# A change to a kernel

A Trainium2 kernel in Tile for eight cores. Each change is traced through the code before it is run; then its result is given, and at the end why.

## The inputs

From the reference program:

~~~python
kernel_name = 'mk_macaron_d1_jaxref_r8_9aa959'
~~~

The reference program's inputs, by name, type and shape, before any split over the cores:

~~~text
L0_attn_x: bfloat16 [8, 512, 128]
L0_attn_w_q: bfloat16 [128, 128]
L0_attn_w_k: bfloat16 [128, 32]
L0_attn_w_v: bfloat16 [128, 32]
L0_attn_w_o: bfloat16 [128, 128]
L0_ffn_ln1_w: bfloat16 [128]
L0_ffn_ln1_b: bfloat16 [128]
L0_ffn_w_qkv: bfloat16 [128, 384]
L0_ffn_w_proj: bfloat16 [128, 128]
L0_ffn_ln2_w: bfloat16 [128]
L0_ffn_ln2_b: bfloat16 [128]
L0_ffn_gate_w: bfloat16 [128, 8]
L0_ffn_gate_b: bfloat16 [8]
L0_ffn_w1: bfloat16 [8, 128, 512]
L0_ffn_w2: bfloat16 [8, 512, 128]
~~~

## The kernel

This version passes the check below.

~~~python
import numpy as np
from concourse import mybir, bass
from concourse.mybir import AluOpType as A, ActivationFunctionType as F
S, D, NT = 512, 128, 4
NE, HID = 8, 512
EPS = 1e-5
F32, F16, B16 = mybir.dt.float32, mybir.dt.float16, mybir.dt.bfloat16
SCALE = 1.0 / np.sqrt(8.0)
SHIFT = 50.0
NB, WB = 2, 3
RLO, RHI = 1e-30, 1e30
def input_shard_spec():
    return {"L0_attn_x": (("core_a", "core_b", "hbm"), None, None)}
def _consts():
    c = np.zeros((128, 132 + 1024), np.float32)
    c[:, :128] = np.eye(128)
    p = np.arange(128)
    for j in range(4):
        c[:, 128 + j] = (p % 32) // 8 == j
    pos = (4 * np.arange(128)[None, :] + np.arange(4)[:, None]).reshape(-1).astype(np.float64)
    inv = 1.0 / 10000.0 ** (np.arange(4) * 2.0 / 8)
    fr = pos[None, :] * inv[p % 4][:, None]
    c[:, 132:644] = np.cos(fr)
    c[:, 644:1156] = np.sin(fr)
    return c.astype(np.float16)
def kernel(tc, ins, outs):
    nc = tc.nc
    V, G, T, SC = nc.vector, nc.gpsimd, nc.tensor, nc.scalar
    PS = bass.MemoryType.PSUM
    ctab = nc.inline_tensor(_consts(), name="ctab")
    x_in = ins["L0_attn_x"]
    with tc.tile_pool(name="const", bufs=1) as cp, tc.tile_pool(name="work", bufs=3) as wp, \
         tc.tile_pool(name="pexp", bufs=20) as pp, tc.tile_pool(name="small", bufs=4) as sp, \
         tc.tile_pool(name="ps_s", bufs=NB, space=PS) as pss, \
         tc.tile_pool(name="ps_m", bufs=1, space=PS) as psm:
        Q1, Q2 = nc.sync, nc.scalar
        xb = cp.tile([128, NT, D], B16, name="xb")
        Q1.dma_start(out=xb[:], in_=x_in[0].rearrange("(p t) d -> p t d", t=NT))
        cst = cp.tile([128, 132], F16, name="cst")
        Q2.dma_start(out=cst[:], in_=ctab[:, 0:132])
        wqkv = cp.tile([128, 384], B16, name="wqkv")
        Q2.dma_start(out=wqkv[:], in_=ins["L0_ffn_w_qkv"][:, :])
        def col(q, name):
            t = cp.tile([128, 1], B16, name=name + "_c")
            q.dma_start(out=t[:], in_=ins[name][:].rearrange("(p o) -> p o", o=1))
            return t
        ln1w, ln1b = col(Q1, "L0_ffn_ln1_w"), col(Q1, "L0_ffn_ln1_b")
        ln2w, ln2b = col(Q1, "L0_ffn_ln2_w"), col(Q1, "L0_ffn_ln2_b")
        wproj = cp.tile([128, D], B16, name="wproj")
        Q1.dma_start(out=wproj[:], in_=ins["L0_ffn_w_proj"][:, :])
        gw = cp.tile([128, NE], B16, name="gw")
        Q1.dma_start(out=gw[:], in_=ins["L0_ffn_gate_w"][:, :])
        gb = cp.tile([1, NE], B16, name="gb")
        Q1.dma_start(out=gb[:], in_=ins["L0_ffn_gate_b"][:].rearrange("(o e) -> o e", o=1))
        w1 = cp.tile([128, NE, HID], B16, name="w1")
        w2 = cp.tile([128, NE, 4, D], B16, name="w2")
        Q1.dma_start(out=w1[:], in_=ins["L0_ffn_w1"].rearrange("e d h -> d e h"))
        Q1.dma_start(out=w2[:], in_=ins["L0_ffn_w2"].rearrange("e (p c) d -> p e c d", c=4))
        awq = cp.tile([128, 128], B16, name="awq")
        awk = cp.tile([128, 32], B16, name="awk")
        awv = cp.tile([128, 32], B16, name="awv")
        awo = cp.tile([128, 128], B16, name="awo")
        rope = cp.tile([128, 1024], F16, name="rope")
        Q1.dma_start(out=awq[:], in_=ins["L0_attn_w_q"][:, :])
        Q1.dma_start(out=awk[:], in_=ins["L0_attn_w_k"][:, :])
        Q1.dma_start(out=awv[:], in_=ins["L0_attn_w_v"][:, :])
        Q1.dma_start(out=awo[:], in_=ins["L0_attn_w_o"][:, :])
        Q1.dma_start(out=rope[:], in_=ctab[:, 132:1156])
        ident = cst[:, 0:128]
        maskj = cst[:, 128:132]
        cosT, sinT = rope[:, 0:512], rope[:, 512:1024]
        neghalf = cp.tile([128, 2], F32, name="neghalf")
        V.memset(neghalf[:], -0.5)
        zero16 = cp.tile([128, 512], F16, name="zero16")
        V.memset(zero16[:], 0.0)
        iota8 = cp.tile([128, NE], F32, name="iota8")
        for e in range(NE):
            V.memset(iota8[:, e : e + 1], float(e))
        m2 = [psm.tile([128, 512], F32, name=f"m{k}") for k in range(2)]
        for w_ in range(14):
            T.matmul(m2[1][:], lhsT=zero16[:, 0:128], rhs=zero16[:], start=True, stop=True)
        ones1 = cp.tile([1, 128], F16, name="ones1")
        V.memset(ones1[:], 1.0)
        ln1w32 = cp.tile([128, 1], F32, name="ln1w32")
        V.tensor_copy(out=ln1w32[:], in_=ln1w[:])
        ln2w32 = cp.tile([128, 1], F32, name="ln2w32")
        G.tensor_copy(out=ln2w32[:], in_=ln2w[:])
        ln2b32 = cp.tile([128, 1], F32, name="ln2b32")
        G.tensor_copy(out=ln2b32[:], in_=ln2b[:])
        wf = cp.tile([128, 384], F16, name="wf")
        V.tensor_scalar(out=wf[:], in0=wqkv[:], scalar1=ln1w32[:], scalar2=None, op0=A.mult)
        bqp = m2[0][:]
        T.matmul(bqp[:, 0:1], lhsT=wqkv[:, 0:128], rhs=ln1b[:], start=True, stop=True)
        T.matmul(bqp[:, 128:256], lhsT=ln1b[:].to_broadcast([128, 128]), rhs=wqkv[:, 256:384], start=True, stop=True)
        bq = cp.tile([128, 1], F32, name="bq")
        V.tensor_copy(out=bq[:], in_=bqp[:, 0:1])
        bv = cp.tile([128, 128], F32, name="bv")
        V.tensor_copy(out=bv[:], in_=bqp[:, 128:256])
        ob = cp.tile([128, NT, D], B16, name="ob")
        rcs = cp.tile([128, 3, NT, 16], F32, name="rcs")
        wk_r = cp.tile([128, 4, 4, 8], B16, name="wk_r")
        wqs = cp.tile([128, 16, 2, 4], B16, name="wqs")
        wks = cp.tile([128, 4, 4, 2, 4], B16, name="wks")
        kv4 = awk[:].rearrange("p (g c) -> p g c", g=4)
        for j in range(4):
            G.tensor_copy(out=wk_r[:, :, j, :], in_=kv4)
        q4 = awq[:].rearrange("p (h u c) -> p h u c", h=16, u=2)
        G.tensor_scalar(out=wqs[:, :, 0, :], in0=q4[:, :, 1, :], scalar1=-1.0, scalar2=0.0, op0=A.mult, op1=A.add)
        G.tensor_copy(out=wqs[:, :, 1, :], in_=q4[:, :, 0, :])
        k4 = awk[:].rearrange("p (g u c) -> p g u c", g=4, u=2)
        for j in range(4):
            G.tensor_scalar(out=wks[:, :, j, 0, :], in0=k4[:, :, 1, :], scalar1=-1.0, scalar2=0.0, op0=A.mult, op1=A.add)
            G.tensor_copy(out=wks[:, :, j, 1, :], in_=k4[:, :, 0, :])
        wk_r2 = wk_r[:].rearrange("p g j c -> p (g j c)")
        wqs2 = wqs[:].rearrange("p h u c -> p (h u c)")
        wks2 = wks[:].rearrange("p g j u c -> p (g j u c)")
        class Att:
            pass
        atts = []
        for i in range(3):
            a = Att()
            a.q = cp.tile([128, NT, 128], F16, name=f"q{i}")
            a.k = cp.tile([128, 4, NT, 128], F16, name=f"k{i}")
            a.nv = 4 if i == 1 else 16
            a.v = cp.tile([128, NT, a.nv, 10], F16, name=f"v{i}")
            G.memset(a.v[:].bitcast(F32)[:, :, :, 4:5], 0.0)
            G.memset(a.v[:, :, :, 8:9], 1.0)
            a.ffn = i != 1
            a.shift = SHIFT if a.ffn else 0.0
            a.res = {}
            a.idx = i
            atts.append(a)
        class Model:
            pe = act = dve = 0.0
            slots = [0.0, 0.0]
            sbuf = [0.0] * NB
            acc = [0.0, 0.0, 0.0]
            next_ps = None
            cal = []
            steal = False
            suffix = ""
            cols = {4: 4000}
            light = False
            pend = []
            cur = None
            lastg = 3
            nsb = 0
        M = Model()
        INF = 1e9
        TICK, T0, WARM = 3.413, 16.4, 3060
        def warm():
            return M.cols.get(int((M.pe + T0) / TICK) - 1, 0) >= WARM
        def pe_add(cost, cols, k=1.62):
            f = 1.0 if warm() else k
            n = int((M.pe + T0) / TICK)
            M.cols[n] = M.cols.get(n, 0) + cols
            M.pe += cost * f
            return cost * f
        def ring():
            k = M.nsb % NB
            M.nsb += 1
            t_, M.sbuf[k] = M.sbuf[k], INF
            return ("s", k, pss.tile([128, WB, 4, 128], F32, tag="s", name="ps"), t_)
        def alloc():
            k = min(range(2), key=lambda j: M.slots[j])
            if M.slots[k] > M.pe + 0.03 and M.steal:
                sl = M.next_ps or (ring() if M.sbuf[M.nsb % NB] <= M.pe + 0.03 else None)
                if sl is not None:
                    M.next_ps = None
                    return sl
            M.slots[k] = INF
            return ("m", k)
        def release(sl, at):
            (M.slots if sl[0] == "m" else M.sbuf)[sl[1]] = at
        def book(base, dur):
            at = base
            M.cal = [c for c in M.cal if c[1] > M.pe - 1.0]
            if dur > 0.0:
                for b0, b1 in M.cal:
                    if at + dur <= b0:
                        break
                    at = max(at, b1)
                M.cal = sorted(M.cal + [(at, at + dur)])
            return at
        class Chain:
            def __init__(self, gen, key, ready, prio):
                self.gen, self.key, self.ready, self.prio = gen, key, ready, prio
                self.need, self.kind, self.npe, self.n = 0, "pe", 0.3, 0
        def stats(src, double, w, k, mvs):
            st = sp.tile([128, 6], F32, tag="st")
            V.bn_stats(out=st[:], in_=src)
            V.bn_aggr(out=mvs, in_=st[:])
            V.tensor_scalar(out=w[:, k : k + 1], in0=mvs[:, 1:2], scalar1=EPS, scalar2=None, op0=A.add)
            if double:
                V.tensor_scalar(out=w[:, k + 1 : k + 2], in0=mvs[:, 1:2], scalar1=1.0 + EPS, scalar2=EPS * EPS, op0=A.mult, op1=A.add)
        def rsqrt(src, double):
            n = 2 if double else 1
            mv = sp.tile([128, 2], F32, tag="mv")
            w = sp.tile([128, 2], F32, tag="w")
            stats(src, double, w, 0, mv)
            rs = sp.tile([128, 2], F32, tag="rs")
            G.tensor_tensor(out=rs[:, 0:n], in0=w[:, 0:n], in1=neghalf[:, 0:n], op=A.pow)
            return mv[:], rs[:]
        def norm(src, mv, rs, k):
            xh = wp.tile([128, 128], F16, tag="xh", bufs=5)
            V.tensor_scalar(out=xh[:], in0=src, scalar1=mv[:, 0:1], scalar2=rs[:, k : k + 1], op0=A.subtract, op1=A.mult)
            return xh
        def mt(k, n=None):
            ap = m2[k[1]][:] if k[0] == "m" else k[2][:, 0].rearrange("p j q -> p (j q)")
            return ap if n is None else ap[:, 0 : n * 128].rearrange("p (a q) -> p a q", a=n)
        def evac(out, src, dur, scale=None, bias=None):
            if M.steal:
                SC.activation(out=out, in_=src, func=F.Identity, scale=1.0 if scale is None else scale, bias=0.0 if bias is None else bias)
                M.act = max(M.act, M.pe + 0.3) + dur
                return 0.0
            if scale is None and bias is None:
                V.tensor_copy(out=out, in_=src)
            elif scale is None:
                V.tensor_scalar(out=out, in0=src, scalar1=bias, scalar2=None, op0=A.add)
            else:
                V.tensor_scalar(out=out, in0=src, scalar1=scale, scalar2=bias, op0=A.mult, op1=A.add)
            return dur
        def trans(xh, k):
            pt = mt(k).bitcast(F16)
            T.transpose(pt[:, 0:128], xh[:], ident)
            return pt
        def qkv(a, t, src, mv, rs, head):
            xh = norm(src, mv, rs, 1 if a.ffn else 0)
            av = None
            if a.ffn:
                av = wp.tile([128, 128], F32, tag="av", bufs=5)
                G.tensor_scalar(out=av[:], in0=src, scalar1=mv[:, 0:1], scalar2=rs[:, 0:1], op0=A.subtract, op1=A.mult)
            a.res[t] = (src, av)
            yield head[0], head[1], head[2], head[3], 1, "pe", 0.15
            sl = alloc()
            pt = trans(xh, sl)
            xT = wp.tile([128, 128], F16, tag="xT")
            d_ = evac(xT[:], pt[:, 0:128], 0.2)
            yield 0.1, d_, 0.55, [sl], 1, "pe", 0.25
            sl = alloc()
            pq = mt(sl, 4)
            mk = maskj.unsqueeze(2).to_broadcast([128, 4, 128])
            if a.ffn:
                T.matmul(pq[:, 1], lhsT=wf[:, 128:256], rhs=xT[:], start=True, stop=True)
                T.matmul(pq[:, 0], lhsT=wf[:, 0:128], rhs=xT[:], start=True, stop=True)
                T.matmul(pq[:, 2], lhsT=xT[:], rhs=wf[:, 256:384], start=True, stop=True)
                if t == 0 and a.idx == 0:
                    SC.activation(out=a.q[:, t], in_=pq[:, 0], func=F.Identity, bias=bq[:], scale=1.0)
                else:
                    evac(a.q[:, t], pq[:, 0], 0.25, bias=bq[:])
                V.tensor_tensor(out=a.k[:, :, t], in0=pq[:, 1:2].to_broadcast([128, 4, 128]), in1=mk, op=A.mult)
                V.tensor_tensor(out=a.v[:, t, :, 0:8], in0=pq[:, 2].rearrange("p (h c) -> p h c", h=16), in1=bv[:].rearrange("p (h c) -> p h c", h=16), op=A.add)
                yield 0.3, 1.05, 1.2, [sl], 0, "end", 0
            else:
                cs = cosT[:, t * 128 : t * 128 + 128]
                sn = sinT[:, t * 128 : t * 128 + 128]
                kr = wp.tile([128, 128], F16, tag="kr")
                for n_, w_ in enumerate((awq[:], wqs2, wk_r2, wks2)):
                    T.matmul(pq[:, n_], lhsT=w_, rhs=xT[:], start=True, stop=True)
                c1 = wp.tile([128, 2, 128], F32, tag="c1")
                c2 = wp.tile([128, 2, 128], F32, tag="c2")
                p4 = pq.rearrange("p (a b) q -> p a b q", b=2)
                V.tensor_tensor(out=c1[:], in0=p4[:, :, 0], in1=cs.unsqueeze(1).to_broadcast([128, 2, 128]), op=A.mult)
                V.tensor_tensor(out=c2[:], in0=p4[:, :, 1], in1=sn.unsqueeze(1).to_broadcast([128, 2, 128]), op=A.mult)
                V.tensor_tensor(out=kr[:], in0=c1[:, 1], in1=c2[:, 1], op=A.add)
                V.tensor_tensor(out=a.q[:, t], in0=c1[:, 0], in1=c2[:, 0], op=A.add)
                V.tensor_tensor(out=a.k[:, :, t], in0=kr[:].unsqueeze(1).to_broadcast([128, 4, 128]), in1=mk, op=A.mult)
                yield 0.4, 1.4, 0.3, [sl], 1, "pe", 0.1
                sl = alloc()
                pv_ = mt(sl)[:, 0:32].rearrange("p (h c) -> p h c", h=4)
                T.matmul(mt(sl)[:, 0:32], lhsT=xT[:], rhs=awv[:], start=True, stop=True)
                V.tensor_copy(out=a.v[:, t, :, 0:8], in_=pv_)
                yield 0.05, 0.1, 1.6, [sl], 0, "end", 0
        def scores(a, units):
            sl = M.next_ps or ring()
            M.next_ps = None
            for j in range(4):
                for b, (t, kt, g) in enumerate(units):
                    T.matmul(sl[2][:, b, j], lhsT=a.k[32 * g : 32 * g + 32, j, kt], rhs=a.q[32 * g : 32 * g + 32, t], start=True, stop=True)
            return sl
        def expo(a, ps, n):
            pe = pp.tile([128, WB, 4, 128], B16, tag="pe")
            SC.activation(out=pe[:, 0:n], in_=ps[:, 0:n], func=F.Exp, bias=-a.shift, scale=SCALE)
            return pe
        def post(i, t):
            a = atts[i]
            src, av = a.res[t]
            sl = alloc()
            acc = mt(sl)[:, 0:144].rearrange("p (h c) -> p h c", h=16)
            for n_ in range(4):
                kt, pes, _ = done[i, t][n_]
                for h in range(16):
                    T.matmul(acc[:, h], lhsT=pes[h // 4][:, h % 4], rhs=a.v[:, kt, h if a.ffn else h // 4, 0:9],
                             start=n_ == 0 and h == 0, stop=n_ == 3 and h == 15, skip_group_check=True)
                M.light = True
                if n_ < 3:
                    yield 0.27, 0.0, ("at", done[i, t][n_ + 1][2]), [], 0, "pe", 0.3
            rc = rcs[:, i, t]
            V.reciprocal(out=rc, in_=acc[:, :, 8])
            y16 = wp.tile([128, 128], F16, tag="y16")
            V.tensor_tensor(out=y16[:].rearrange("p (h c) -> p h c", h=16), in0=acc[:, :, 0:8],
                            in1=rc.unsqueeze(2).to_broadcast([128, 16, 8]), op=A.mult)
            yield 0.3, 0.4, 0.95, [sl], 1, "pe", 0.15
            sl = alloc()
            py = trans(y16, sl)
            yT = wp.tile([128, 128], F16, tag="yT")
            d_ = evac(yT[:], py[:, 0:128], 0.2)
            yield 0.1, d_, 0.55, [sl], 1, "pe", 0.15
            sl = alloc()
            z = mt(sl)
            T.matmul(z[:, 0:128], lhsT=yT[:], rhs=(wproj if a.ffn else awo)[:], start=True, stop=True)
            rn = cp.tile([128, 128], F32, name=f"rn{i}_{t}{M.suffix}")
            last = [0.1, 1.0, 2.6, [sl]]
            if a.ffn:
                f = wp.tile([128, 128], F32, tag="f")
                V.tensor_tensor(out=f[:], in0=z[:, 0:128], in1=av[:], op=A.add)
                mv, rs = rsqrt(f[:], False)
                xh = norm(f[:], mv, rs, 0)
                hf_ = wp.tile([128, 128], F32, tag="hf")
                G.tensor_scalar(out=hf_[:], in0=f[:], scalar1=0.5, scalar2=0.0, op0=A.mult, op1=A.add)
                base = wp.tile([128, 128], F32, tag="base", bufs=4)
                G.tensor_tensor(out=base[:], in0=hf_[:], in1=src, op=A.add)
                yield 0.1, 0.9, 2.5, [sl], 1, "pe", 0.15
                sl = alloc()
                pt = trans(xh, sl)
                xg = wp.tile([128, 1, 128], F16, tag="xg", bufs=4)
                d_ = evac(xg[:, 0], pt[:, 0:128], 0.25, scale=ln2w32[:], bias=ln2b32[:])
                yield 0.1, d_, 0.65, [sl], 1, "pe", 0.15
                sl = alloc()
                pg = mt(sl)
                T.matmul(pg[:, 0:8], lhsT=xg[:, 0], rhs=gw[:], start=True, stop=False)
                T.matmul(pg[:, 0:8], lhsT=ones1[:], rhs=gb[:], start=False, stop=True)
                mx = sp.tile([128, 8], F32, tag="mx")
                ix = sp.tile([128, 8], mybir.dt.uint32, tag="ix")
                V.max(out=mx[:], in_=pg[:, 0:8])
                V.max_index(out=ix[:], in_max=mx[:], in_values=pg[:, 0:8])
                oh = sp.tile([128, 8], F16, tag="oh")
                V.tensor_tensor(out=oh[:], in0=iota8[:], in1=ix[:, 0:1].to_broadcast([128, 8]), op=A.is_equal)
                oq = sp.tile([128, 8], F32, tag="oq")
                G.tensor_scalar(out=oq[:], in0=oh[:], scalar1=0.25, scalar2=0.0, op0=A.mult, op1=A.add)
                yield 0.1, 0.3, 1.0, [sl], 1, "pe", 0.3
                xe = wp.tile([128, NE, 128], F16, tag="xe")
                for hf in range(2):
                    sl = alloc()
                    pm = mt(sl, 4)
                    for e in range(4):
                        T.matmul(pm[:, e], lhsT=oh[:, 4 * hf + e : 4 * hf + e + 1].to_broadcast([128, 128]), rhs=ident, start=True, stop=True)
                    V.tensor_tensor(out=xe[:, 4 * hf : 4 * hf + 4], in0=pm, in1=xg[:].to_broadcast([128, 4, 128]), op=A.mult)
                    yield 0.3, 0.6, 0.2 if hf == 0 else 1.0, [sl], 1, "pe", 0.28 if hf == 0 else 0.27
                hs = wp.tile([128, 4, 128], F16, tag="hs")
                h2 = wp.tile([128, 4, 128], F16, tag="h2")
                for c2_ in range(2):
                    sl = alloc()
                    ph = mt(sl, 2)
                    for cc_ in range(2):
                        c = 2 * c2_ + cc_
                        for e in range(NE):
                            T.matmul(ph[:, cc_], lhsT=w1[:, e, c::4], rhs=xe[:, e], start=e == 0, stop=e == NE - 1)
                            if e == 3 or (e == 7 and cc_ == 0):
                                yield 0.27, 0.0, 0.0, [], 0, "pe", 0.27
                    hs_, h2_ = hs[:, 2 * c2_ : 2 * c2_ + 2], h2[:, 2 * c2_ : 2 * c2_ + 2]
                    d_ = evac(hs_, ph, 0.33)
                    release(sl, M.pe + 1.0)
                    V.tensor_tensor(out=h2_, in0=hs_, in1=hs_, op=A.mult)
                    G.tensor_scalar(out=h2_, in0=h2_, scalar1=0.044715, scalar2=1.0, op0=A.mult, op1=A.add)
                    G.tensor_tensor(out=h2_, in0=h2_, in1=hs_, op=A.mult)
                    if c2_ == 0:
                        yield 0.27, 0.2 + d_, 0.0, [], 1, "pe", 0.27
                yield 0.27, 0.2 + d_, 2.1, [], 0, "act", 0.52
                th = wp.tile([128, 512], F16, tag="th")
                SC.activation(out=th[:], in_=h2[:].rearrange("p c q -> p (c q)"), func=F.Tanh, scale=0.7978845608028654)
                gl = wp.tile([128, 4, 128], F16, tag="gl")
                V.scalar_tensor_tensor(out=gl[:].rearrange("p c q -> p (c q)"), in0=th[:], scalar=1.0, in1=hs[:].rearrange("p c q -> p (c q)"), op0=A.add, op1=A.mult)
                yield 0.52, 0.6, 0.95, [], 1, "pe", 0.27
                ym = wp.tile([128, NE, 128], F16, tag="ym")
                for hf in range(2):
                    sl = alloc()
                    py2 = mt(sl, 4)
                    for c in range(4):
                        T.matmul(py2, lhsT=gl[:, c], rhs=w2[:, 4 * hf : 4 * hf + 4, c, :], start=c == 0, stop=c == 3)
                        if c < 3:
                            yield 0.27, 0.0, 0.0, [], 0, "pe", 0.27
                    V.tensor_tensor(out=ym[:, 4 * hf : 4 * hf + 4], in0=py2, in1=oq[:, 4 * hf : 4 * hf + 4].unsqueeze(2).to_broadcast([128, 4, 128]), op=A.mult)
                    yield 0.27, 0.6, 0.0 if hf == 0 else 1.0, [sl], 1, "pe", 0.27 if hf == 0 else 0.55
                sl = alloc()
                for e in range(NE):
                    T.matmul(mt(sl)[:, 0:128], lhsT=ident, rhs=ym[:, e], start=e == 0, stop=e == NE - 1)
                V.tensor_tensor(out=rn[:] if i < 2 else ob[:, t], in0=mt(sl)[:, 0:128], in1=base[:], op=A.add)
                last = [0.55, 0.8, 2.4, [sl]]
            else:
                V.tensor_tensor(out=rn[:], in0=z[:, 0:128], in1=src, op=A.add)
            if i < 2:
                mv, rs = rsqrt(rn[:], atts[i + 1].ffn)
                yield from qkv(atts[i + 1], t, rn[:], mv, rs, last)
            else:
                yield last[0], last[1], last[2], last[3], 0, "end", 0
        mask32 = cp.tile([128, 4], F32, name="mask32")
        V.tensor_copy(out=mask32[:], in_=maskj)
        rdy = {}
        chains = []
        todo = {i: [(t, kt) for t in range(4) for kt in range(4)] for i in range(3)}
        done = {(i, t): [] for i in range(3) for t in range(4)}
        every = [cp.tile([128, 8, D], B16, name=f"every{t}") for t in range(NT)]
        coll = []
        checked = []
        def opened(co, dst):
            if not co:
                cm = tc.collective(replica_groups=[list(range(8))], shared_outs=[e_[:] for e_ in dst], sems=len(dst))
                co.extend([cm, cm.__enter__()])
        def send(t):
            cc = coll[1]
            inc = cc.remote_dma_broadcast_einops(every[t][:], ob[:, t], remote_sem=cc.sems[t], repeat="R p f -> S p R f")
            cc.wait_inc(cc.sems[t], inc, acquire=[every[t][:]])
            nc.sync.dma_start(out=outs[0].rearrange("r (p t) d -> p r t d", t=NT)[:, :, t], in_=every[t][:])
        def run(ch):
            kind = ch.kind
            ready = ch.ready
            ch.n += 1
            try:
                cost, dve, lat, rel, need, nkind, npe = next(ch.gen)
            except StopIteration:
                chains.remove(ch)
                return
            if kind == "act":
                st = max(M.act, ready)
                M.act = st + cost
                base = M.act + 0.2
            else:
                pe_add(cost, 144 if M.light else cost * 1900)
                M.light = False
                base = M.pe + 0.25
            d0 = book(base, dve)
            M.dve = d0 + dve
            for s_ in rel:
                release(s_, d0 + dve + 0.15)
            ch.ready = max(M.pe, lat[1]) if isinstance(lat, tuple) else d0 + lat - 0.25
            ch.need, ch.kind, ch.npe = need, nkind, npe
            if nkind == "end":
                rdy[ch.key] = ch.ready
                chains.remove(ch)
                for _ in ch.gen:
                    pass
                if ch.key[0] == 3:
                    send(ch.key[1])
        ones32 = cp.tile([128, 1], F16, name="ones32")
        V.memset(ones32[:], 1.0)
        flag = cp.tile([1, 1], mybir.dt.int32, name="flag")
        fmine = cp.tile([128, 2], B16, name="fmine")
        fall = cp.tile([128, 8, 2], B16, name="fall")
        def guard():
            n = 3 * NT * 16
            r2 = rcs[:].rearrange("p i t h -> p (i t h)")
            lo = wp.tile([128, n], F16, tag="lo")
            cnt = sp.tile([128, 1], F32, tag="cnt")
            c16 = sp.tile([128, 1], F16, tag="c16")
            V.tensor_scalar(out=lo[:], in0=r2, scalar1=RLO, scalar2=None, op0=A.is_ge)
            V.scalar_tensor_tensor(out=lo[:], in0=r2, scalar=RHI, in1=lo[:], op0=A.is_le, op1=A.mult)
            V.reduce_sum(out=cnt[:], in_=lo[:], axis=mybir.AxisListType.X)
            V.tensor_copy(out=c16[:], in_=cnt[:])
            yield 0.0, 1.0, 1.0, [], 1, "pe", 0.05
            sl = alloc()
            T.matmul(mt(sl)[:, 0:1], lhsT=c16[:].to_broadcast([128, 128]), rhs=ones32[:], start=True, stop=True)
            V.tensor_scalar(out=fmine[:], in0=mt(sl)[:, 0:1].to_broadcast([128, 2]), scalar1=float(128 * n) - 0.5, scalar2=None, op0=A.is_lt)
            yield 0.03, 0.1, 0.5, [sl], 0, "end", 0
            opened(coll, every + [fall])
            cc = coll[1]
            inc = cc.remote_dma_broadcast_einops(fall[:], fmine[:], remote_sem=cc.sems[NT], repeat="R p f -> S p R f")
            cc.wait_inc(cc.sems[NT], inc, acquire=[fall[:]])
            V.reduce_max(out=flag[:], in_=fall[0:1].rearrange("p r f -> p (r f)"), axis=mybir.AxisListType.X)
        def exact():
            M.steal, M.suffix = False, "x"
            M.slots = [0.0, 0.0]
            M.next_ps = None
            def drain(gen):
                for y_ in gen:
                    for s_ in y_[3]:
                        release(s_, 0.0)
            for t in range(NT):
                drain(qkv(atts[0], t, xb[:, t], mv4[:, t], rs4[:, t], (0.0, 0.0, 0.0, [])))
            for i in range(3):
                a = atts[i]
                for t in range(NT):
                    px = [[pp.tile([128, WB, 4, 128], B16, tag="pe", name="pe") for _ in range(2)] for _ in range(NT)]
                    pes = [[px[kt][g // 2][:, g % 2] for g in range(4)] for kt in range(NT)]
                    for h in range(16):
                        g, j = h // 4, h % 4
                        T.matmul(m2[0][:], lhsT=a.q[32 * g : 32 * g + 32, t], rhs=a.k[32 * g : 32 * g + 32, j], start=True, stop=True)
                        mx = sp.tile([128, 1], F32, tag="rmax")
                        V.reduce_max(out=mx[:], in_=m2[0][:], axis=mybir.AxisListType.X)
                        nm = sp.tile([128, 1], F32, tag="nmax")
                        V.tensor_scalar(out=nm[:], in0=mx[:], scalar1=-SCALE, scalar2=None, op0=A.mult)
                        ex = wp.tile([128, 512], F16, tag="ex")
                        SC.activation(out=ex[:], in_=m2[0][:], func=F.Exp, bias=nm[:], scale=SCALE)
                        pt = m2[1][:].bitcast(F16)
                        for kt in range(NT):
                            T.transpose(pt[:, kt * 128 : kt * 128 + 128], ex[:, kt * 128 : kt * 128 + 128], ident)
                        for kt in range(NT):
                            V.tensor_copy(out=pes[kt][g][:, j], in_=pt[:, kt * 128 : kt * 128 + 128])
                    done[i, t] = [(kt, pes[kt], 0.0) for kt in range(NT)]
                    drain(post(i, t))
        def run_act(limit):
            for ch in sorted(chains, key=lambda c: c.ready):
                if ch.kind == "act" and ch.ready <= limit:
                    run(ch)
        def filler(gap):
            n = int(min(gap, 4.0) / (0.14 if warm() else 0.215))
            if M.next_ps is None and M.sbuf[M.nsb % NB] <= M.pe:
                M.next_ps = ring()
            if M.next_ps is not None:
                dst = M.next_ps[2][:, 0, 0:2].rearrange("p j q -> p (j q)")
            else:
                k = min(range(2), key=lambda j: M.slots[j])
                if M.slots[k] > M.pe:
                    return
                dst = m2[k][:, 0:256]
            for _ in range(n):
                T.matmul(dst, lhsT=zero16[:, 0:128], rhs=zero16[:, 0:256], start=True, stop=True)
                pe_add(0.14, 256, 1.55)
        def pick():
            best = None
            for i in range(3):
                for t, kt in todo[i]:
                    if (i, t) in rdy and (i, kt) in rdy:
                        tt = max(rdy[i, t], rdy[i, kt])
                        key = (max(tt - M.pe, 0.0), i, t, kt)
                        if best is None or key < best[0]:
                            best = (key, i, t, kt, tt)
            return best
        with tc.manual_schedule(engines={mybir.EngineType.PE, mybir.EngineType.Activation}):
            mv4 = cp.tile([128, NT, 2], F32, name="mv4")
            w4 = cp.tile([128, NT, 2], F32, name="w4")
            rs4 = cp.tile([128, NT, 2], F32, name="rs4")
            for t in range(NT):
                stats(xb[:, t], True, w4[:, t], 0, mv4[:, t])
            G.tensor_tensor(out=rs4[:], in0=w4[:], in1=neghalf[:, 0:1].unsqueeze(2).to_broadcast([128, NT, 2]), op=A.pow)
            for t in range(NT):
                ch = Chain(qkv(atts[0], t, xb[:, t], mv4[:, t], rs4[:, t], (0.0, 0.23, 0.6, [])), (0, t), 0.0, t)
                chains.append(ch)
                run(ch)
            while chains or any(todo.values()) or M.pend:
                if not checked and not any(todo.values()) and not M.pend and all(c.key[0] == 3 and c.n >= 4 for c in chains):
                    checked.append(1)
                    ch = Chain(guard(), (9, 0), 0.0, -1)
                    chains.append(ch)
                    run(ch)
                now = M.pe
                sc_t = INF
                best = pick()
                if M.pend or best is not None:
                    sc_t = max(0.0 if M.pend else best[4], 0.0 if M.next_ps else M.sbuf[M.nsb % NB])
                if sc_t <= now + 0.02:
                    units = []
                    while len(units) < WB and (M.pend or best is not None):
                        if not M.pend:
                            _, i, t, kt, tt = best
                            if tt > now + 0.02 or (units and i != M.cur[0]):
                                break
                            todo[i].remove((t, kt))
                            M.cur = (i, t)
                            ent = [kt, [None] * 4, INF]
                            done[i, t].append(ent)
                            M.pend = [(t, kt, (M.lastg + 1 + g) % 4, ent) for g in range(4)]
                            best = pick()
                        units.append(M.pend.pop(0))
                        M.lastg = units[-1][2]
                    a = atts[M.cur[0]]
                    n = len(units)
                    _, sk, ps, _ = scores(a, [u[:3] for u in units])
                    pe_add(0.38, 128 * n, 1.45)
                    st = max(M.act, M.pe + 0.2)
                    run_act(st + 0.05)
                    st = max(M.act, M.pe + 0.2)
                    pe = expo(a, ps, n)
                    M.act = st + 0.052 + 0.426 * n
                    M.sbuf[sk] = M.act + 0.17
                    for b, (t, kt, g, ent) in enumerate(units):
                        ent[1][g] = pe[:, b]
                        if all(e_ is not None for e_ in ent[1]):
                            ent[2] = M.act + 0.2
                            if len(done[a.idx, t]) == 4 and all(e_[2] < INF for e_ in done[a.idx, t]):
                                ch = Chain(post(a.idx, t), (a.idx + 1, t), done[a.idx, t][0][2], a.idx * 4 + t)
                                ch.need, ch.npe = 1, 0.3
                                chains.append(ch)
                    continue
                run_act(now)
                hit = False
                M.steal = not M.pend and (best is None or best[4] > now + 1.2) and M.act < now + 0.6
                nxt = sc_t
                for ch in sorted(chains, key=lambda c: (c.key[0] == 3, -c.key[1] if c.key[0] == 3 and not any(todo.values()) else c.prio)):
                    if ch.kind != "pe":
                        nxt = min(nxt, max(ch.ready, now + 0.05))
                        continue
                    fr = min(M.slots) if ch.need else 0.0
                    if M.steal and ch.need:
                        fr = 0.0 if M.next_ps else min(fr, M.sbuf[M.nsb % NB])
                    r = max(ch.ready, fr)
                    if r <= now + 0.02 and (now + ch.npe * (1.0 if warm() else 1.62) <= sc_t + 0.35):
                        run(ch)
                        hit = True
                        break
                    nxt = min(nxt, max(r, now + 0.05))
                if hit:
                    continue
                if nxt - now > 0.15:
                    filler(nxt - now)
                M.pe = max(nxt, now + 0.02, M.pe)
        coll[0].__exit__(None, None, None)
        bad = nc.values_load(flag[0:1, 0:1], min_val=0, max_val=1)
        with tc.If(bad != 0):
            exact()
            coll.clear()
            opened(coll, every)
            for t in range(NT):
                send(t)
            coll[0].__exit__(None, None, None)
~~~

## The check

Each version is built for the chip and then run in the instruction-level simulator with its race detector on. The run must end, and the outputs must be finite and agree with the reference within bounds. A version can fail by a data race, a semaphore race, a deadlock, NaN or inf, wrong values, a read of memory that it has not written, or a refusal by the build. The simulator fills memory that was never written with NaN and refuses most reads of bytes that still belong to an earlier tile. Tile gives a tile its slot at its first write; tiles of one tag take their slots in the order in which the code first writes them, while other ready work may be reordered; a deadlock over slots is found when the kernel is built.

## Change 1, to the kernel above

~~~diff
--- before.py
+++ after.py
@@ -29,7 +29,7 @@
     PS = bass.MemoryType.PSUM
     ctab = nc.inline_tensor(_consts(), name="ctab")
     x_in = ins["L0_attn_x"]
-    with tc.tile_pool(name="const", bufs=1) as cp, tc.tile_pool(name="work", bufs=3) as wp, \
+    with tc.tile_pool(name="const", bufs=1) as cp, tc.tile_pool(name="work", bufs=4) as wp, \
          tc.tile_pool(name="pexp", bufs=20) as pp, tc.tile_pool(name="small", bufs=4) as sp, \
          tc.tile_pool(name="ps_s", bufs=NB, space=PS) as pss, \
          tc.tile_pool(name="ps_m", bufs=1, space=PS) as psm:
@@ -142,9 +142,12 @@
             cols = {4: 4000}
             light = False
             pend = []
+            lent = []
             cur = None
             lastg = 3
             nsb = 0
+        class Lent:
+            pass
         M = Model()
         INF = 1e9
         TICK, T0, WARM = 3.413, 16.4, 3060
@@ -161,17 +164,45 @@
             M.nsb += 1
             t_, M.sbuf[k] = M.sbuf[k], INF
             return ("s", k, pss.tile([128, WB, 4, 128], F32, tag="s", name="ps"), t_)
+        def lend():
+            for o in M.lent:
+                for b in range(WB):
+                    if o.times[b] <= M.pe + 0.03:
+                        return o, b
+            return None
+        def lendable():
+            return bool(M.next_ps) or M.sbuf[M.nsb % NB] <= M.pe + 0.03
+        def extra():
+            return min([INF] + [t_ for o in M.lent for t_ in o.times] + [0.0 if M.next_ps else M.sbuf[M.nsb % NB]])
         def alloc():
             k = min(range(2), key=lambda j: M.slots[j])
             if M.slots[k] > M.pe + 0.03 and M.steal:
-                sl = M.next_ps or (ring() if M.sbuf[M.nsb % NB] <= M.pe + 0.03 else None)
-                if sl is not None:
+                got = lend()
+                if got is None and lendable():
+                    o = Lent()
+                    o.k, o.tile, o.times = None, M.next_ps or ring(), [0.0] * WB
+                    o.k = o.tile[1]
                     M.next_ps = None
-                    return sl
+                    M.lent.append(o)
+                    got = o, 0
+                if got is not None:
+                    got[0].times[got[1]] = INF
+                    return ("r", got[0], got[1])
             M.slots[k] = INF
             return ("m", k)
         def release(sl, at):
-            (M.slots if sl[0] == "m" else M.sbuf)[sl[1]] = at
+            if sl[0] == "m":
+                M.slots[sl[1]] = at
+                return
+            o = sl[1]
+            o.times[sl[2]] = at
+            if o not in M.lent and max(o.times) < INF:
+                M.sbuf[o.k] = max(o.times)
+        def reclaim():
+            for o in M.lent:
+                if max(o.times) < INF:
+                    M.sbuf[o.k] = max(o.times)
+            M.lent = []
         def book(base, dur):
             at = base
             M.cal = [c for c in M.cal if c[1] > M.pe - 1.0]
@@ -206,7 +237,7 @@
             V.tensor_scalar(out=xh[:], in0=src, scalar1=mv[:, 0:1], scalar2=rs[:, k : k + 1], op0=A.subtract, op1=A.mult)
             return xh
         def mt(k, n=None):
-            ap = m2[k[1]][:] if k[0] == "m" else k[2][:, 0].rearrange("p j q -> p (j q)")
+            ap = m2[k[1]][:] if k[0] == "m" else k[1].tile[2][:, k[2]].rearrange("p j q -> p (j q)")
             return ap if n is None else ap[:, 0 : n * 128].rearrange("p (a q) -> p a q", a=n)
         def evac(out, src, dur, scale=None, bias=None):
             if M.steal:
@@ -503,10 +534,13 @@
                 if ch.kind == "act" and ch.ready <= limit:
                     run(ch)
         def filler(gap):
+            got = lend() if M.steal else None
             n = int(min(gap, 4.0) / (0.14 if warm() else 0.215))
-            if M.next_ps is None and M.sbuf[M.nsb % NB] <= M.pe:
+            if got is None and M.next_ps is None and M.sbuf[M.nsb % NB] <= M.pe:
                 M.next_ps = ring()
-            if M.next_ps is not None:
+            if got is not None:
+                dst = got[0].tile[2][:, got[1], 0:2].rearrange("p j q -> p (j q)")
+            elif M.next_ps is not None:
                 dst = M.next_ps[2][:, 0, 0:2].rearrange("p j q -> p (j q)")
             else:
                 k = min(range(2), key=lambda j: M.slots[j])
@@ -584,15 +618,17 @@
                     continue
                 run_act(now)
                 hit = False
-                M.steal = not M.pend and (best is None or best[4] > now + 1.2) and M.act < now + 0.6
+                M.steal = bool(not M.pend) and (best is None or best[4] > now + 1.2) and M.act < now + 0.6
+                if not M.steal and M.lent:
+                    reclaim()
                 nxt = sc_t
-                for ch in sorted(chains, key=lambda c: (c.key[0] == 3, -c.key[1] if c.key[0] == 3 and not any(todo.values()) else c.prio)):
+                for ch in sorted(chains, key=lambda c: (c.key[0] == 3, c.n if c.key[0] == 3 and not any(todo.values()) and not M.pend else 0, c.prio)):
                     if ch.kind != "pe":
                         nxt = min(nxt, max(ch.ready, now + 0.05))
                         continue
                     fr = min(M.slots) if ch.need else 0.0
                     if M.steal and ch.need:
-                        fr = 0.0 if M.next_ps else min(fr, M.sbuf[M.nsb % NB])
+                        fr = min(fr, extra())
                     r = max(ch.ready, fr)
                     if r <= now + 0.02 and (now + ch.npe * (1.0 if warm() else 1.62) <= sc_t + 0.35):
                         run(ch)
~~~

### Trace

1. Diff in order.
- `work` pool goes from 3 to 4 buffers (all `wp` tags without their own `bufs`).
- `M.lent` and class `Lent` are added.
- `lend`, `lendable`, `extra` and `reclaim` are added; `alloc` and `release` are rewritten. One "s" tile (`[128, 3, 4, 128]` F32, three banks) can now serve three chain stages, one bank each.
- `mt` gets `k[1].tile[2][:, k[2]]`.
- `filler` may write a free lent bank.
- The main loop calls `reclaim()` when stealing stops. The final layer's sort uses `c.n` in place of the reversed tile index, and `fr` uses `extra()`.

2. Space. The default-depth `work` tags are xT, kr, y16, yT (256 B each), c1, c2 (1024 each), f, hf (512 each), xe and ym (2048 each), hs, h2, th, gl (1024 each), lo (384) and ex (1024): 13696 B per depth. Four deep is 54784; xh, av, base and xg add 6912. `pexp` is 20 × 3072 = 61440. Constants come to about 65 KB, counting w1 and w2 16384, k 12288, 24 `rn` tiles 12288 and `every` 8192. The total is near 190 KB, against about 208 KiB usable by the Trainium skill's SBUF page. PSUM is unchanged: 2 × 3 + 2 = 8 banks.

3. Shapes and names. `ring()` returns `("s", k, tile, t_)`, so `o.tile[2]` is the tile and `o.k = o.tile[1]` the slot. `[:, b]` is 4 × 128 × 4 = 2048 B, exactly one bank at a bank boundary. The old code used the same slice with b fixed at 0. Filler's `[:, got[1], 0:2]` gives 256 columns, matching `rhs=zero16[:, 0:256]`. `scores` still returns the ring tuple, so `_, sk, ps, _` unpacks.

4. First trips. Four chains start with `best` None, so `steal` is true. t=0 takes m0 and t=1 takes m1. If t=2 finds both busy, `lend()` is None and `lendable()` sees `sbuf[0] = 0`: `ring()` hands out slot 0, sets `sbuf[0] = INF`, and bank 0 is marked INF. If t=3 finds both busy too, it takes bank 1. Filler then finds bank 2. Can it hit a held bank? No: a held bank has `times[b] = INF`, and `lend` demands `<= M.pe + 0.03`.

5. Can slot k be handed out again while a chain still uses a bank of the old tile? On in-order PE that could be a slot deadlock. While lent, `sbuf[k]` stays INF. `reclaim` sets it only if `max(o.times) < INF`; otherwise the last `release` does, through `o not in M.lent and max(o.times) < INF`. Each stage's final use of `sl` precedes its release: `ph` is evacuated before `release(sl, M.pe + 1.0)`, the `acc` divide precedes its yield, and the `rn` add precedes the yield carrying `last`. So the next tile in slot k is first written after every access to the old one has been emitted.

6. Does `alloc` fall through to a busy "m" slot? The chain is picked with `r <= now + 0.02`, and `extra()` covers the same lent times and ring slot that `alloc` tests at +0.03. `M.pe` does not move in between. Every yield that leads to an `alloc` carries need 1. The fallback is therefore not reached with a held m slot.

7. Accumulation. In a lent bank, `acc` uses `start` only on n_=0, h=0 and accumulates across yields. The skill's PSUM page says a first matmul clears bits over its whole 2 KiB bank and only that bank. Neighbouring chains sit in other banks of the tile, so their starts cannot clear these bits. In `ph`, the cc_=0 group has finished when cc_=1 starts. Reads by VectorE or ScalarE beside PE writes fall in different banks, and within one bank Tile orders the pair.

8. Can the model's clock run to INF? `sc_t` is computed before `reclaim`, and lent tiles hold `sbuf` at INF. With `chains` empty and the next ring slot lent, `nxt` would be 1e9 and the test `e_[2] < INF` would then never hold. As NB = 2, after one lend the next ring slot is the other one, so unless `scores` moves the ring on before `reclaim`, both tiles must be lent. That takes two m slots and three banks busy at once, hence several live chains. Before the last chain of a layer ends, earlier tiles make pairs ready; `best[4]` within 1.2 turns stealing off and `reclaim` runs while chains remain. A lone chain holds at most about two places, under five. In the last layer `sc_t` is INF anyway and the loop ends with the chains. This path looks closed, though it rests on the timing model.

9. The new sort. Ordering by `c.n` drives the four final chains in lockstep. Could a fourth chain's `xe`, `hs`, `gl` or `ym` wait for the first chain's, whose last reads come later on PE or behind later PE work? With depth 3 that would be a cycle. With depth 4 each chain writes each of these tags once per `post`, and there are four chains. Layers do not overlap here: layer i+1's `post` needs all four kt, so all layer-i chains have ended. `base`, `xg` and small-pool `oh`, `oq`, `mx`, `ix` are 4 deep; `xh` is 5 deep with at most one unread per chain. `xT` now has 4.

10. Guard before `send`. `send` needs `coll[1]`, which the guard's tail fills. The guard starts when every remaining key-3 chain has n >= 4 and sorts ahead of them at prio -1 with the False first key. The least advanced chain now goes first, so the last tile reaches n = 4 early, as with the reversed order before. A finishing chain still has some twenty steps after step 4. The exact clock cannot be formed by hand, so a small risk stays. At n = 4 the reciprocal into `rcs` is already emitted, so the guard reads written values.

11. Fallback. `exact()` sets `steal` False and both slots to 0, so `alloc` returns only "m", and `drain` releases at 0. Leftover `M.lent` is not consulted.

12. Weighing. No certain fault was found. The riskiest new access is a chain's use of a lent bank after `reclaim`. It is closed by `if o not in M.lent and max(o.times) < INF`, with `sbuf[k]` held at INF until then. Lockstep is matched by four buffers. The residue is an unforeseen slot cycle from the model's schedule. The forecast is that the version passes.

Verdict before the run: it passes the check (chance of passing: 82 in 100).

### Result

The version passed the check.

## Why change 1 passed

A near version deadlocked:

~~~text
concourse.bass_interp.DeadlockException: Deadlock detected!
Tile ym_3294 (needed by I-3299, InstTensorTensor from kernel.py::414) is waiting for a slot of tag 'ym' (without tag= or offset=, a tile's tag is its name) of pool 'work' (bufs=3); all of that tag's slots are held by ym_3261, ym_3263, ym_3287.
If the tiles on a line above must be live at the same time, raise bufs= for their tag or give some of them another tag.
Core 0, ins I-3301, InstMatmult from kernel.py::411 deadlocked waiting for instruction I-3299, InstTensorTensor from kernel.py::414 to complete in instruction I-3301
[cut]
~~~

From that version to this one:

~~~diff
--- before.py
+++ after.py
@@ -30,5 +30,5 @@
     ctab = nc.inline_tensor(_consts(), name="ctab")
     x_in = ins["L0_attn_x"]
-    with tc.tile_pool(name="const", bufs=1) as cp, tc.tile_pool(name="work", bufs=3) as wp, \
+    with tc.tile_pool(name="const", bufs=1) as cp, tc.tile_pool(name="work", bufs=4) as wp, \
          tc.tile_pool(name="pexp", bufs=20) as pp, tc.tile_pool(name="small", bufs=4) as sp, \
          tc.tile_pool(name="ps_s", bufs=NB, space=PS) as pss, \
~~~

The weakest place is the last layer's `ym`. The new sort key `c.n if c.key[0] == 3 ...` picks the least advanced chain, so four `post` chains advance nearly in lockstep. Each first writes its own `ym` at `ym[:, 4 * hf : 4 * hf + 4]`. That slot is free again only after `T.matmul(mt(sl)[:, 0:128], lhsT=ident, rhs=ym[:, e], ...)`, which is issued later on PE, whose order `tc.manual_schedule` fixes.

The near version differs only in `bufs=3`. There `ym_3294`, needed by I-3299, found all slots held by `ym_3261`, `ym_3263` and `ym_3287`. PE stood at I-3301, waiting for I-3299. That is likely a `py2` matmul waiting for the multiply that reads its PSUM bank. The holders' closing matmuls likely lie behind it on PE, so no slot could free.

With `bufs=4` each of the four chains has a slot. Layers do not add a fifth: a later layer's `post` needs every `kt`, so earlier chains have ended. In the passing kernel before the change, `-c.key[1]` favoured one tile over the others, and three slots were enough.

That a slot is given at first write is stated with the check; that a slot stays held until its tile is done is shown by the message. The near version's deadlock is found at build, so nothing reaches a chip. A chip run of this version: not run.

The trace in hindsight. The forecast was right. Step 9 decided it: it named the lockstep of four chains, the tags `xe`, `hs`, `gl` and `ym`, the cycle at depth 3 and the one-write-per-`post` count that makes four enough. The near run confirms it for `ym`. One detail of step 4 is false: on the first trip no chain is ready, so `filler` already takes slot 0 with `M.next_ps = ring()`, and a first lend then uses `M.next_ps` rather than seeing `sbuf[0] = 0`. The same tile is lent either way, so its conclusion stands. The result settles step 8's doubt over the model's clock, step 10's doubt over the guard's start and step 12's residue of an unseen slot cycle, for this schedule. Step 12 ranked the lent bank after `reclaim` as the riskiest access, above the slot count that the near run shows to be decisive. Steps 8 and 10 rested partly on the timing model, which could not be run by hand.

To carry over. When a change makes generated chains advance in lockstep on an engine whose order is fixed, count for each pool tag how many chains write it before any issues its last read, and compare that with `bufs`.
